# A change to a kernel

A Trainium2 kernel in raw Bass. Each change is traced through the code before it is run; then its result is given, and at the end why.

## The inputs

The reference program's inputs, by name, type and shape:

~~~text
x: float32 [64, 64, 256]
cond_1024: float32 [64, 256]
L0_cond_W_qkv: float32 [256, 768]
L0_cond_b_qkv: float32 [768]
L0_cond_W_proj: float32 [256, 256]
L0_cond_b_proj: float32 [256]
L0_cond_W_fc1: float32 [256, 1024]
L0_cond_b_fc1: float32 [1024]
L0_cond_W_fc2: float32 [1024, 256]
L0_cond_b_fc2: float32 [256]
L0_cond_W_ada: float32 [256, 1536]
L0_cond_b_ada: float32 [1536]
L1_cond_w_proj: float32 [512, 256]
L1_cond_b_proj: float32 [512]
L1_cond_rms_weight: float32 [256]
~~~

## The kernel

This version passes the check below. Parts that the changes do not touch are left out, as marked.

~~~python
from contextlib import ExitStack
import concourse.bass as bass
from concourse import mybir
F32 = mybir.dt.float32
F32R = mybir.dt.float32r
BF16 = mybir.dt.bfloat16
ALU = mybir.AluOpType
ACT = mybir.ActivationFunctionType
AX = mybir.AxisListType
P = 128
BATCH, SEQ, D = 64, 64, 256
HEADS = 16
HD = D // HEADS
HID = 1024
TOK = 512
NB = TOK // SEQ
TILES = BATCH * SEQ // TOK
NS = TOK // P
KC = D // P
FC = HID // P
PAIRS = HEADS // 2
NI = PAIRS // KC
VW = HD + 1
# ... lines 24 to 29 stand in the diff
class Ring:
    def __init__(self, banks, filled, emptied, order, absent):
        self.banks, self.sem_filled, self.sem_emptied = banks, filled, emptied
# ... lines 33 to 46 left out
    def bank(self, name, turn):
        return self.banks[self.place(name, turn)[0]]
    def free(self, name, turn):
        b, before = self.place(name, turn)
        return self.sem_emptied[b], before
    def filled(self, name, turn):
        b, before = self.place(name, turn)
        return self.sem_filled[b], before + 1
    def emptied(self, name, turn):
        b, before = self.place(name, turn)
        return self.sem_emptied[b], before + 1
    def signal_filled(self, name, turn):
        return self.sem_filled[self.place(name, turn)[0]], 1
    def signal_emptied(self, name, turn):
        return self.sem_emptied[self.place(name, turn)[0]], 1
def wait(eng, sem, value):
    if isinstance(value, int) and value <= 0:
        return
    eng.wait_ge(sem, value)
# ... lines 66 to 69 left out
def build(nc, x, cT, c, w_qkv, bT_qkv, b_v, w_proj, b_proj, w_fc1, bT_fc1, w_fc2, b_fc2, w_ada, bT_ada,
          b_ada, w1T, b1, rms_w, ident, fold, select, out):
    with ExitStack() as ctx:
        def sb(name, shape, dt=F32):
# ... lines 74 to 83 stand in the diff
        bv = sb("bv", [P, D])
        bp = sb("bp", [P, D])
        b2 = sb("b2", [P, D])
        idn = sb("idn", [P, P])
        fld = sb("fld", [P, SEQ])
        sel = sb("sel", [P, NI, P], F32R)
# ... lines 90 to 108 stand in the diff
        gate1 = sb("gate1", [P, NS, D])
        st1 = sb("st1", [P, NS, 6])
        mv1 = sb("mv1", [P, NS, 2])
        ve1 = sb("ve1", [P, NS])
# ... lines 113 to 133 stand in the diff
        st2 = sb("st2", [P, NS, 6])
# ... lines 135 to 152 stand in the diff
        gb = [ctx.enter_context(nc.psum_tensor(f"gb{i}", [P, TOK], F32)) for i in range(2)]
        tb = [ctx.enter_context(nc.psum_tensor(f"tb{i}", [P, TOK], F32)) for i in range(2)]
        fc1_names = [f"fc1_{j}" for j in range(FC)]
        gemm = Ring(gb, [sem(f"gemm_filled{i}") for i in range(2)], [sem(f"gemm_emptied{i}") for i in range(2)],
                    ["q0", "k0", "q1", "k1", "v0", "v1", *fc1_names, "fc2_0", "fc2_1", "proj0", "proj1"],
                    {-1: ("",), 0: ("fc",), TILES: ("q", "k", "v", "proj")})
        misc = Ring(tb, [sem(f"misc_filled{i}") for i in range(2)], [sem(f"misc_emptied{i}") for i in range(2)],
# ... lines 160 to 166 left out
        weights_in = sem("weights_in")
        mlp_weights_in = sem("mlp_weights_in")
# ... lines 169 to 171 left out
        zeros_set = sem("zeros_set")
        scratch_out = sem("scratch_out")
        x_in_ready = sem("x_in_ready")
        mod1_in = sem("mod1_in")
        gate1_in = sem("gate1_in")
        mod2_in = sem("mod2_in")
        vec2_in = sem("vec2_in")
        x_res_ready = sem("x_res_ready")
# ... lines 180 to 185 stand in the diff
        parts_out = [sem(f"parts_out_{n}{c}") for c in range(KC) for n in "qk"]
        stacks_in = [sem(f"stacks_in{c}") for c in range(KC)]
# ... lines 188 to 190 left out
        attn_gated = sem("attn_gated")
        x1_ready = sem("x1_ready")
# ... lines 193 to 199 stand in the diff
        msq_ready = sem("msq_ready")
        rms_ready = sem("rms_ready")
# ... lines 202 to 205 left out
        def turns(eng, body):
            body(0, attn=True, mlp=False, late=False, more=True)
            body(1, attn=True, mlp=True, late=False, more=True)
            with eng.Fori(2, TILES - 1) as t:
                body(t, attn=True, mlp=True, late=True, more=True)
# ... lines 211 to 223 stand in the diff
                sp.dma_start(dst[:], src).then_inc(cond_in, 16)
            for k, g in enumerate((2, 5)):
                sp.dma_start(bada[:, k, :], b_ada[:, g * D:(g + 1) * D].partition_broadcast(BATCH).rearrange(
                    "p a f -> p (a f)")).then_inc(cond_in, 16)
            sp.dma_start(bc[:], b1.partition_broadcast(BATCH).rearrange("p a f -> p (a f)")).then_inc(cond_in, 16)
            sp.dma_start(rmsw[:], rms_w.partition_broadcast(BATCH).rearrange("p a f -> p (a f)")).then_inc(cond_in, 16)
            sp.dma_start(x_in[:], x_v[0]).then_inc(x_in_ready, 16)
            for dst, src in ((idn, ident), (fld, fold), (sel32, select), (bqk, bT_qkv), (b1T, bT_fc1)):
# ... lines 232 to 245 stand in the diff
            def store(tile, k):
                sp.wait_ge(y_ready, tile * 2 + k + 1)
                sp.dma_start(row(out_v, tile)[:, 2 * k:2 * k + 2, :], xo[:, 2 * k:2 * k + 2, :]
                             ).then_inc(y_stored[k], 16)
            def body(t, attn, mlp, late, more):
# ... lines 251 to 273 left out
                if more:
                    sp.wait_ge(hn1_ready, (t + 1) * NS)
                    sp.wait_ge(x_res_ready, t + 1)
                    sp.dma_start(x_in[:], row(x_v, t + 1)).then_inc(x_in_ready, 16)
# ... lines 278 to 283 stand in the diff
                                     row(scr_v, u)[h, :, 1:4, :].partition_broadcast(SEQ)).then_inc(vec2_in, 16)
                    store(u, 0)
                if more:
                    sp.wait_ge(attn_gated, (t + 1) * 2)
# ... lines 288 to 294 left out
        def _(pe):
# ... lines 296 to 305 left out
            for n, g in enumerate((2, 5)):
                for k in range(KC):
                    last = mm(gb[1][0:BATCH, n * D:(n + 1) * D], sil[:, k, :], Wada[:, k, g * D:(g + 1) * D],
# ... lines 309 to 312 left out
            for k in range(KC):
                last = nc.tensor.transpose(tb[0][:, k * BATCH:(k + 1) * BATCH], cq[:, k * P:(k + 1) * P],
                                           idn[0:BATCH, 0:BATCH])
            last.then_inc(prep_pe, 1)
            pe.wait_ge(prep, PREP_CQT)
            for k in range(KC):
# ... lines 319 to 325 stand in the diff
                wait(pe, *misc.free(name, t))
                for s in range(NS):
# ... lines 328 to 349 stand in the diff
                st = name.startswith("sT")
                wait(pe, *logit.free(name, t))
# ... lines 352 to 358 stand in the diff
                        tk = slice(b * SEQ, (b + 1) * SEQ)
                        for i in range(NI):
                            head = 2 * (c * NI + i) + j
                            last = mm(lg[j * SEQ:(j + 1) * SEQ, i, tk], stat[0:ST, head, tk], mov[0:ST, head, tk],
                                      start=(not st), stop=True, skip_group_check=True)
                last.then_inc(*logit.signal_filled(name, t))
            def turn_max(c, t):
# ... lines 366 to 368 left out
                for b in range(NB):
                    last = mm(misc.bank(n, t)[0:4 * NI, b * SEQ:(b + 1) * SEQ],
# ... lines 371 to 373 left out
            def rows_of_next(turn):
                pe.wait_ge(hn1_ready, (turn + 2) * NS)
                to_features("h1_0", turn, hn)
                to_features("h1_1", turn, hn)
            rows_of_next(-1)
            def body(t, attn, mlp, late, more):
# ... lines 380 to 394 stand in the diff
                    to_features("h2_1", t, hn)
                if attn:
# ... lines 397 to 422 stand in the diff
                    pe.wait_ge(*gemm.emptied("v1", t))
                    for n in ("pv0", "pv1", "pv2", "pv3"):
                        wait(pe, *misc.free(n, t))
                        for bb in range(2):
                            b = 2 * int(n[2]) + bb
                            for p in range(PAIRS):
                                last = mm(misc.bank(n, t)[bb * SEQ:(bb + 1) * SEQ, p * 2 * VW:(p + 1) * 2 * VW],
# ... lines 430 to 449 stand in the diff
            act.wait_ge(cond_in, COND_ALL)
            nc.scalar.activation(sg[:], cTs[:], ACT.Exp, scale=-1.0).then_inc(prep_act, 1)
            act.wait_ge(consts_in, CONSTS_ALL)
            nc.scalar.mul(bqk_s[:], bqk[:], SCALE).then_inc(prep_act, 1)
            act.wait_ge(prep_act, 2)
# ... lines 455 to 477 stand in the diff
                    if c == 0 and not (isinstance(t, int) and t == 0):
                        act.wait_ge(*misc.filled("pv2", u))
                        act.wait_ge(*misc.filled("pv3", u))
                    nc.scalar.activation(pT[:, c * NI:(c + 1) * NI, :], lg[:], ACT.Exp
                                         ).then_inc(*logit.signal_emptied(f"sT{c}", t))
# ... lines 483 to 496 stand in the diff
                    squares(w, 1)
# ... lines 498 to 503 stand in the diff
                    max_rows(0)
                if mlp:
                    gelu(fc1_names[3:5])
# ... lines 507 to 509 left out
                if mlp:
                    gelu(fc1_names[5:7])
                if attn:
                    probabilities(1)
# ... lines 514 to 524 stand in the diff
                    squares(u, 0)
            turns(act, body)
        @block.vector
        def _(dve):
            v = nc.vector
            steps = [0]
            def link(ins):
                steps[0] += 1
                ins.then_inc(prep, 1)
# ... lines 534 to 543 stand in the diff
            link(v.memset(ones[:], 1.0))
            dve.wait_ge(cond_in, COND_ALL)
# ... lines 546 to 582 left out
            link(v.tensor_copy(tok_vec[:, 3, :], emb[:, D:2 * D]))
            assert steps[0] == PREP_TOK
# ... lines 585 to 590 stand in the diff
                    last = v.bn_stats(st[:, s, :], src[:, s, :])
                last.then_inc(step, 1)
                dve.wait_ge(step, base + 1)
                v.memset(waited[:], 0.0)
                for s in range(NS):
                    last = v.bn_aggr(mv[:, s, :], st[:, s, :])
                last.then_inc(step, 1)
                dve.wait_ge(step, base + 2)
                v.tensor_scalar(ve[:], mv[:, :, 1], eps, None, ALU.add).then_inc(step, 1)
                dve.wait_ge(rstd, t + 1)
# ... lines 601 to 613 stand in the diff
                v.tensor_tensor(dst[:, 2 * h:2 * h + 2, :], gemm.bank(name, t)[:].rearrange("p (s f) -> p s f", s=2),
                                bias[:].unsqueeze(1).broadcast_to([P, 2, D]), ALU.add
                                ).then_inc(*gemm.signal_emptied(name, t))
            def ln1(t):
                dve.wait_ge(x_in_ready, (t + 1) * 16)
# ... lines 619 to 648 stand in the diff
                                    negate=True).then_inc(*logit.signal_emptied(f"s{c}", t))
                    dve.wait_ge(*logit.emptied(f"s{c}", t))
# ... lines 651 to 654 left out
                    dve.wait_ge(nmax_step, t * 4 + 2 * c + 2)
                    for j, r in halves_of:
# ... lines 657 to 662 stand in the diff
                        last = v.scalar_tensor_tensor(xo[:, s, :], xo[:, s, :], rms[:, s:s + 1], vec2[:, s, 1, :],
# ... lines 664 to 671 stand in the diff
                    for n in ("v0", "v1"):
                        dve.wait_ge(*gemm.filled(n, t))
                        halves_of = ((0, slice(0, SEQ)), (1, slice(SEQ, P)))
                        for h, r in halves_of:
                            for j, to in halves_of:
                                last = v.tensor_tensor(
                                    v2[to, :, :, j, 0:HD].rearrange("p (a h) q d -> p a h q d", h=2)[
                                        :, 2 * int(n[1]):2 * int(n[1]) + 2, h, :, :],
                                    gemm.bank(n, t)[r, :].rearrange("p (a q j d) -> p a q j d", a=2, j=2, d=HD)[
                                        :, :, :, j, :],
# ... lines 682 to 701 stand in the diff
                        dve.wait_ge(*misc.filled(n, t))
# ... lines 703 to 715 left out
                if attn:
                    dve.wait_ge(*misc.filled("oT0", t))
# ... lines 718 to 737 stand in the diff
                pool.wait_ge(*gemm.emptied(name, turn))
# ... lines 739 to 752 stand in the diff
                def mean_square(tile, k):
                    s = slice(2 * k, 2 * k + 2)
                    pool.wait_ge(ssq_ready, tile * NS + 2 * k + 2)
                    g.tensor_tensor(msq[:, s], ssq[:, s], epss[:, s], ALU.add).then_inc(msq_ready, 1)
                    pool.wait_ge(msq_ready, tile * 2 + k + 1)
                    power(msq[:, s], rms[:, s], rms_ready)
                def shift_rows(tile, k):
# ... lines 760 to 789 stand in the diff
           L0_cond_W_fc2, L0_cond_b_fc2, L0_cond_W_ada, L0_cond_b_ada, L1_cond_w_proj, L1_cond_b_proj,
# ... lines 791 to 794 left out
    def chunks(w):
        w = np.asarray(w)
        return w.reshape(-1, P, w.shape[1]).transpose(1, 0, 2)
    def columns(b):
        return np.asarray(b).reshape(-1, P).T
# ... lines 800 to 839 left out
~~~

## The check

Each version is built for the chip and then run in the instruction-level simulator with its race detector on. The run must end, and the outputs must be finite and agree with the reference within bounds. A version can fail by a data race, a semaphore race, a deadlock, NaN or inf, wrong values, a read of memory that it has not written, or a refusal by the build. The simulator fills memory that was never written with NaN and refuses most reads of bytes that still belong to an earlier tile. The race detector takes semaphore waits and drains, with what follows from them, as order. Queue order serves between TensorE's matmuls and transposes, except in the row-tile case below; on another engine it does not order a compute instruction's write after an earlier compute instruction's read, whatever the distance. It also counts as data races, when nothing orders them, two engines on one PSUM bank and 32-partition quadrant, reads included; two matmuls from different row tiles of one tiling mode into one bank and quadrant; and two Pool instructions in which different Q7 cores both read or both write the same 16 partitions, the cores being counted from each operand's start partition. A wait on an engine's compute instruction covers its earlier compute instructions. Most reads of SBUF or PSUM bytes last written under another tensor's name are refused, padding included.

## Change 1, to the kernel above

~~~diff
--- before.py
+++ after.py
@@ -24,6 +24,8 @@
 NPR = 6
 Q_RUNS, K_RUNS = ((0, 3, 0, 0), (3, 2, 1, 0), (5, 1, 2, 0)), ((0, 3, 0, 1), (3, 2, 0, 1), (5, 1, 0, 0))
 ST = HD * NPR
+QK = ("q0", "k0", "q1", "k1")
+WHOLE = 4
 LN_EPS, RMS_EPS, Q_EPS = 1e-6, 1e-6, 1e-5
 ROUND = 1.5 * 2.0**23
 SCALE = float(HD) ** -0.5
@@ -74,10 +76,10 @@
             return ctx.enter_context(nc.sbuf_tensor(name, shape, dt))
         def sem(name):
             return ctx.enter_context(nc.semaphore(name))
-        Wqkv = sb("Wqkv", [P, KC, 3 * D])
+        Wqkv = [sb(f"Wqkv_{n}", [P, KC, 3 * D], F32R) for n in ("hi", "lo")]
         Wp = sb("Wp", [P, KC, D])
-        W1 = sb("W1", [P, KC, HID])
-        W2 = sb("W2", [P, FC, D])
+        W1 = [sb(f"W1_{n}", [P, KC, HID], F32R) for n in ("hi", "lo")]
+        W2 = [sb(f"W2_{n}", [P, FC, D], F32R) for n in ("hi", "lo")]
         bqk = sb("bqk", [P, 4])
         bqk_s = sb("bqk_s", [P, 4])
         b1T = sb("b1T", [P, FC])
@@ -90,19 +92,9 @@
         halves = sb("halves", [P, NS])
         epss = sb("epss", [P, NS])
         waited = sb("waited", [P, 1])
-        cTs = sb("cTs", [P, KC, BATCH])
-        sil = sb("sil", [P, KC, BATCH])
-        sg = sb("sg", [P, KC, BATCH])
         badaT = sb("badaT", [P, 8])
-        bada = sb("bada", [BATCH, 2, D])
-        cb = sb("cb", [BATCH, D])
-        cq = sb("cq", [BATCH, D])
-        cqT = sb("cqT", [P, KC, BATCH])
         cst = sb("cst", [BATCH, 4])
         wst = sb("wst", [P, 4])
-        ones = sb("ones", [P, P])
-        mod_all = sb("mod_all", [P, TILES, 8, NB])
-        tok_vec = sb("tok_vec", [BATCH, 4, D])
         x_in = sb("x_in", [P, NS, D])
         x_res = sb("x_res", [P, NS, D])
         mod1 = sb("mod1", [P, 4, NB])
@@ -113,21 +105,23 @@
         rs1 = sb("rs1", [P, NS])
         hn = sb("hn", [P, NS, D])
         hS = sb("hS", [P, KC, TOK])
-        hT1 = sb("hT1", [P, KC, TOK])
-        qk32 = sb("qk32", [P, 2 * KC, TOK])
-        qparts = sb("qparts", [P, KC, 3, TOK], BF16)
-        kparts = sb("kparts", [P, KC, 3, TOK], BF16)
+        hT1 = [sb(f"hT1_{n}", [P, KC, TOK], F32R) for n in ("hi", "lo")]
+        whole = sb("whole", [P, WHOLE, TOK])
         qst = sb("qst", [P, HEADS, TOK], BF16)
         kst = sb("kst", [P, HEADS, TOK], BF16)
-        rd = sb("rd", [P, TOK])
         v2 = sb("v2", [P, NB, PAIRS, 2, VW])
         nmax = sb("nmax", [P, KC, NI, NB])
         nmaxU = sb("nmaxU", [P, KC, NB, 2, NI, 2])
-        nmaxT = sb("nmaxT", [P, KC, TOK], F32R)
         pT = sb("pT", [P, PAIRS, TOK])
         rden = sb("rden", [P, NS, HEADS])
-        o = sb("o", [P, NS, D])
-        oT = sb("oT", [P, KC, TOK])
+        parts = pT[:, 0:6, :].bitcast(BF16).rearrange("p a (x n) -> p (a x) n", x=2)
+        qparts = parts[:, 0:6, :].rearrange("p (c a) n -> p c a n", c=KC)
+        kparts = parts[:, 6:12, :].rearrange("p (c a) n -> p c a n", c=KC)
+        rd = pT[:, 6, :]
+        sq = pT[:, 7, :].rearrange("p (s f) -> p s f", f=D)
+        oT = hS
+        o = hn
+        hw = hn[:].rearrange("p s f -> p (s f)").rearrange("p (k n) -> p k n", k=KC)
         x1 = sb("x1", [P, NS, D])
         mod2 = sb("mod2", [P, 4, NB])
         vec2 = sb("vec2", [P, NS, 3, D])
@@ -135,18 +129,28 @@
         mv2 = sb("mv2", [P, NS, 2])
         ve2 = sb("ve2", [P, NS])
         rs2 = sb("rs2", [P, NS])
-        hT2 = sb("hT2", [P, KC, TOK])
-        gT = sb("gT", [P, FC, TOK])
+        hT2 = [sb(f"hT2_{n}", [P, KC, TOK], F32R) for n in ("hi", "lo")]
+        gT = [sb(f"gT_{n}", [P, FC, TOK], F32R) for n in ("hi", "lo")]
+        nmaxT = gT[1][0:4 * NI, FC - KC:FC, :]
         xo = sb("xo", [P, NS, D])
-        sq = sb("sq", [P, NS, D])
         ssq = sb("ssq", [P, NS])
         msq = sb("msq", [P, NS])
         rms = sb("rms", [P, NS])
-        Wada = gT[:, 0:6, :].rearrange("p a b -> p (a b)").rearrange("p (k n) -> p k n", k=KC)
+        Wada = qst[:, 0:12, :].bitcast(F32).rearrange("p a b -> p (a b)").rearrange("p (k n) -> p k n", k=KC)
         Wc, Wcq = pT[:, 0:KC, :], pT[:, KC:2 * KC, :]
         sel32 = pT[:, 4, :].rearrange("p (i q) -> p i q", i=NI)
         emb, bc, rmsw = pT[0:BATCH, 5, :], pT[0:BATCH, 6, :], pT[0:BATCH, 7, 0:D]
+        tok_vec = o[0:BATCH, :, :]
+        cTs, sil, sg, cqT = (whole[:, 0, k * P:(k + 1) * P].rearrange("p (k b) -> p k b", k=KC) for k in range(4))
+        ones = whole[:, 1, 0:P]
+        mod_all = whole[:, 2, :].rearrange("p (t v b) -> p t v b", t=TILES, v=8)
+        bada, cb, cq = x1[0:BATCH, 0:2, :], x1[0:BATCH, 2, :], x1[0:BATCH, 3, :]
+        Wqkv32 = kst[:, 0:6, :].bitcast(F32).rearrange("p a b -> p (a b)").rearrange("p (k n) -> p k n", k=KC)
+        flat = vec2[:].rearrange("p s v f -> p (s v f)")
+        W1_32 = flat[:, 0:KC * HID].rearrange("p (k n) -> p k n", k=KC)
+        W2_32 = [flat[:, KC * HID:].rearrange("p (k n) -> p k n", n=D), xo]
         scr = nc.dram_tensor("scr", (BATCH, 4, D), F32, kind="Internal").ap()
+        scr_mod = nc.dram_tensor("scr_mod", (P, TILES, 8, NB), F32, kind="Internal").ap()
         scr_qk = [[nc.dram_tensor(f"scr_{n}{c}", (P, NPR, TOK), BF16, kind="Internal").ap() for n in "qk"]
                   for c in range(KC)]
         lg = ctx.enter_context(nc.psum_tensor("lg", [P, NI, TOK], F32))
@@ -180,6 +184,8 @@
         ln1_step = sem("ln1_step")
         ln1_rstd = sem("ln1_rstd")
         hn1_ready = sem("hn1_ready")
+        hw1_ready = sem("hw1_ready")
+        hT1_hi = sem("hT1_hi")
         hT1_ready = sem("hT1_ready")
         parts_step = sem("parts_step")
         parts_ready = sem("parts_ready")
@@ -193,7 +199,13 @@
         ln2_step = sem("ln2_step")
         ln2_rstd = sem("ln2_rstd")
         hn2_ready = sem("hn2_ready")
+        hw2_ready = sem("hw2_ready")
+        hT2_hi = sem("hT2_hi")
         hT2_ready = sem("hT2_ready")
+        g_hi = sem("g_hi")
+        g_ready = sem("g_ready")
+        w_hi = sem("w_hi")
+        w_ready = sem("w_ready")
         mlp_gated = sem("mlp_gated")
         x2_ready = sem("x2_ready")
         ssq_ready = sem("ssq_ready")
@@ -211,13 +223,16 @@
             body(TILES - 1, attn=True, mlp=True, late=True, more=False)
             body(TILES, attn=False, mlp=True, late=True, more=False)
             body(TILES + 1, attn=False, mlp=False, late=True, more=False)
+        mlp_splits = [(W1_32[:, k, :], (W1[0][:, k, :], W1[1][:, k, :])) for k in range(KC)] + [
+            (W2_32[k][:], (W2[0][:, k * FC // 2:(k + 1) * FC // 2, :], W2[1][:, k * FC // 2:(k + 1) * FC // 2, :]))
+            for k in range(2)]
         x_v = x.rearrange("(t s p) f -> t p s f", s=NS, p=P)
         out_v = out.rearrange("(t s p) f -> t p s f", s=NS, p=P)
         scr_v = scr.rearrange("(t s h) v f -> t h s v f", s=NS, h=2)
         def mods(t, v):
             if isinstance(t, int):
-                return mod_all[:, t, v:v + 4, :]
-            return mod_all[:, bass.ds(t, 1), v:v + 4, :].squeeze(1)
+                return scr_mod[:, t, v:v + 4, :]
+            return scr_mod[:, bass.ds(t, 1), v:v + 4, :].squeeze(1)
         @block.sync
         def _(sp):
             for dst, src in ((cTs, cT), (cb, c), (Wada, w_ada), (Wc, w1T), (badaT, bT_ada)):
@@ -232,14 +247,16 @@
                 sp.dma_start(dst[:], src).then_inc(consts_in, 16)
             for dst, src in ((bv, b_v), (bp, b_proj), (b2, b_fc2)):
                 sp.dma_start(dst[:], src.partition_broadcast(P).rearrange("p a f -> p (a f)")).then_inc(consts_in, 16)
-            sp.dma_start(Wqkv[:], w_qkv).then_inc(weights_in, 16)
+            sp.dma_start(Wqkv32[:], w_qkv).then_inc(weights_in, 16)
             sp.dma_start(Wp[:], w_proj).then_inc(weights_in, 16)
-            sp.dma_start(W1[:], w_fc1).then_inc(mlp_weights_in, 16)
-            sp.dma_start(W2[:], w_fc2).then_inc(mlp_weights_in, 16)
+            sp.dma_start(W1_32[:], w_fc1).then_inc(mlp_weights_in, 16)
+            for k, half in enumerate(W2_32):
+                sp.dma_start(half[:], w_fc2[:, k * FC // 2:(k + 1) * FC // 2, :]).then_inc(mlp_weights_in, 16)
             sp.wait_ge(prep, PREP_TOK)
             sp.dma_start(scr, tok_vec[:]).then_inc(scratch_out, 16)
-            sp.dma_start(mod1[:], mod_all[:, 0, 0:4, :]).then_inc(mod1_in, 16)
-            sp.wait_ge(scratch_out, 16)
+            sp.dma_start(scr_mod, mod_all).then_inc(scratch_out, 16)
+            sp.wait_ge(scratch_out, 32)
+            sp.dma_start(mod1[:], mods(0, 0)).then_inc(mod1_in, 16)
             for h in range(2):
                 sp.dma_start(gate1[h * SEQ:(h + 1) * SEQ, :, :], scr_v[0, h, :, 0, :].partition_broadcast(SEQ)
                              ).then_inc(gate1_in, 16)
@@ -278,6 +295,8 @@
                     sp.wait_ge(hT1_ready, (t + 1) * KC)
                     sp.dma_start(mod1[:], mods(t + 1, 0)).then_inc(mod1_in, 16)
                 if mlp:
+                    if isinstance(u, int) and u == 0:
+                        sp.wait_ge(w_ready, W_SPLITS)
                     wait(sp, y_ready, u * 2)
                     for h in range(2):
                         sp.dma_start(vec2[h * SEQ:(h + 1) * SEQ, :, :, :],
@@ -319,7 +338,6 @@
                 last = mm(lg[0:BATCH, 0, :], cqT[:, k, :], Wcq[:, k, :], start=(k == 0), stop=(k == KC - 1))
             last.then_inc(prep_pe, 1)
             pe.wait_ge(prep, PREP_ALL)
-            pe.wait_ge(weights_in, 32)
             pe.wait_ge(zeros_set, ZEROS_ALL)
             def to_features(name, t, src):
                 c = int(name[-1])
@@ -328,22 +346,36 @@
                     last = nc.tensor.transpose(misc.bank(name, t)[:, s * P:(s + 1) * P],
                                                src[:, s, c * P:(c + 1) * P], idn[:])
                 last.then_inc(*misc.signal_filled(name, t))
-            def fc1(names, t, u):
+            def product(dst, stationary, moving, chunks):
+                pairs = ((0, 0), (0, 1), (1, 0))
+                for k in range(chunks):
+                    for n, (a, b) in enumerate(pairs):
+                        last = mm(dst, stationary(a, k), moving(b, k), start=(k == 0 and n == 0),
+                                  stop=(k == chunks - 1 and n == len(pairs) - 1))
+                return last
+            def columns_out(name, t, w, col, src):
+                wait(pe, *gemm.free(name, t))
+                product(gemm.bank(name, t)[:], lambda a, k: w[a][:, k, col:col + P], lambda b, k: src[b][:, k, :], KC
+                        ).then_inc(*gemm.signal_filled(name, t))
+            def fc1(names, t):
                 for n in names:
-                    j = int(n[4:])
-                    wait(pe, *gemm.free(n, t))
-                    for k in range(KC):
-                        last = mm(gemm.bank(n, t)[:], W1[:, k, j * P:(j + 1) * P], hT2[:, k, :],
-                                  start=(k == 0), stop=(k == KC - 1))
-                    last.then_inc(*gemm.signal_filled(n, t))
-            def rows_out(name, t, src, w, chunks):
+                    columns_out(n, t, W1, int(n[4:]) * P, hT2)
+            def rows_out(name, t, src, w, col, chunks):
                 h = int(name[-1])
                 wait(pe, *gemm.free(name, t))
                 for s in range(2):
                     tok = (2 * h + s) * P
-                    for k in range(chunks):
-                        last = mm(gemm.bank(name, t)[:, s * D:(s + 1) * D], src[:, k, tok:tok + P], w[:, k, :],
-                                  start=(k == 0), stop=(k == chunks - 1))
+                    last = product(gemm.bank(name, t)[:, s * D:(s + 1) * D], lambda a, k: src[a][:, k, tok:tok + P],
+                                   lambda b, k: w[b][:, k, col:col + D], chunks)
+                last.then_inc(*gemm.signal_filled(name, t))
+            def project(name, t):
+                h = int(name[-1])
+                wait(pe, *gemm.free(name, t))
+                for s in range(2):
+                    tok = (2 * h + s) * P
+                    for k in range(KC):
+                        last = mm(gemm.bank(name, t)[:, s * D:(s + 1) * D], oT[:, k, tok:tok + P], Wp[:, k, :],
+                                  start=(k == 0), stop=(k == KC - 1))
                 last.then_inc(*gemm.signal_filled(name, t))
             def logits(name, t):
                 c = int(name[-1])
@@ -352,7 +384,7 @@
                 if st:
                     pe.wait_ge(*misc.emptied(f"max{c}", t))
                     for i in range(NI):
-                        mm(lg[:, i, :], sel[:, i, :], nmaxT[:, c, :], start=True, stop=False, skip_group_check=True)
+                        mm(lg[:, i, :], sel[0:4 * NI, i, :], nmaxT[:, c, :], start=True, stop=False, skip_group_check=True)
                 stat, mov = (kst, qst) if st else (qst, kst)
                 for j in range(2):
                     for b in range(NB):
@@ -380,15 +412,10 @@
                 u = t - 1
                 if attn:
                     pe.wait_ge(hT1_ready, (t + 1) * KC)
-                    for n in ("q0", "k0", "q1", "k1"):
-                        col = (D if n[0] == "k" else 0) + int(n[1]) * P
-                        wait(pe, *gemm.free(n, t))
-                        for k in range(KC):
-                            last = mm(gemm.bank(n, t)[:], Wqkv[:, k, col:col + P], hT1[:, k, :],
-                                      start=(k == 0), stop=(k == KC - 1))
-                        last.then_inc(*gemm.signal_filled(n, t))
-                    rows_out("v0", t, hT1, Wqkv[:, :, 2 * D:3 * D], KC)
-                    rows_out("v1", t, hT1, Wqkv[:, :, 2 * D:3 * D], KC)
+                    for n in QK:
+                        columns_out(n, t, Wqkv, (D if n[0] == "k" else 0) + int(n[1]) * P, hT1)
+                    rows_out("v0", t, hT1, Wqkv, 2 * D, KC)
+                    rows_out("v1", t, hT1, Wqkv, 2 * D, KC)
                 if mlp:
                     pe.wait_ge(hn2_ready, (u + 1) * NS)
                     to_features("h2_0", t, hn)
@@ -397,26 +424,26 @@
                     pe.wait_ge(stacks_in[0], (t + 1) * STACK_LOADS)
                     logits("s0", t)
                 if mlp:
-                    pe.wait_ge(mlp_weights_in, 32)
+                    pe.wait_ge(w_ready, W_SPLITS)
                     pe.wait_ge(hT2_ready, (u + 1) * KC)
-                    fc1(fc1_names[0:3], t, u)
+                    fc1(fc1_names[0:3], t)
                 if attn:
                     pe.wait_ge(stacks_in[1], (t + 1) * STACK_LOADS)
                     logits("s1", t)
                     turn_max(0, t)
                 if mlp:
-                    fc1(fc1_names[3:5], t, u)
+                    fc1(fc1_names[3:5], t)
                 if attn:
                     turn_max(1, t)
                     logits("sT0", t)
                 if mlp:
-                    fc1(fc1_names[5:7], t, u)
+                    fc1(fc1_names[5:7], t)
                 if attn:
                     logits("sT1", t)
                 if more:
                     rows_of_next(t)
                 if mlp:
-                    fc1(fc1_names[7:8], t, u)
+                    fc1(fc1_names[7:8], t)
                 if attn:
                     pe.wait_ge(*logit.emptied("sT1", t))
                     pe.wait_ge(*gemm.emptied("v0", t))
@@ -430,20 +457,22 @@
                                           pT[:, p, b * SEQ:(b + 1) * SEQ],
                                           v2[:, b, p, :, :].rearrange("p j e -> p (j e)"), start=True, stop=True)
                         last.then_inc(*misc.signal_filled(n, t))
+                if mlp:
+                    pe.wait_ge(g_ready, (u + 1) * FC)
+                    rows_out("fc2_0", t, gT, W2, 0, FC)
+                if attn:
                     pe.wait_ge(*misc.emptied("pv2", t))
                     pe.wait_ge(*misc.emptied("pv3", t))
                     to_features("oT0", t, o)
                     to_features("oT1", t, o)
                 if mlp:
-                    pe.wait_ge(*gemm.emptied(f"fc1_{FC - 2}", t))
-                    pe.wait_ge(*gemm.emptied(f"fc1_{FC - 1}", t))
-                    rows_out("fc2_0", t, gT, W2, FC)
-                    rows_out("fc2_1", t, gT, W2, FC)
-                if attn:
+                    rows_out("fc2_1", t, gT, W2, 0, FC)
+                if attn:
+                    pe.wait_ge(weights_in, 32)
                     pe.wait_ge(*misc.emptied("oT0", t))
                     pe.wait_ge(*misc.emptied("oT1", t))
-                    rows_out("proj0", t, oT, Wp, KC)
-                    rows_out("proj1", t, oT, Wp, KC)
+                    project("proj0", t)
+                    project("proj1", t)
             turns(pe, body)
         @block.scalar
         def _(act):
@@ -455,23 +484,24 @@
             def squares(tile, k):
                 act.wait_ge(x2_ready, tile * 2 + k + 1)
                 for s in (2 * k, 2 * k + 1):
-                    nc.scalar.activation(sq[:, s, :], xo[:, s, :], ACT.Square, scale=float(D) ** -0.5,
+                    nc.scalar.activation(sq[:, s % 2, :], xo[:, s, :], ACT.Square, scale=float(D) ** -0.5,
                                          accum_out=ssq[:, s:s + 1]).then_inc(ssq_ready, 1)
             def body(t, attn, mlp, late, more):
                 u, w = t - 1, t - 2
                 def queries_keys(n):
                     c = int(n[1])
                     act.wait_ge(*gemm.filled(n, t))
-                    if n[0] == "q":
-                        ins = nc.scalar.activation(qk32[:, c, :], gemm.bank(n, t)[:], ACT.Identity,
-                                                   bias=bqk_s[:, c:c + 1], scale=SCALE)
-                    else:
-                        ins = nc.scalar.activation(qk32[:, KC + c, :], gemm.bank(n, t)[:], ACT.Identity,
-                                                   bias=bqk[:, KC + c:KC + c + 1])
+                    for dst in (whole[:, QK.index(n), :], (kparts if n[0] == "k" else qparts)[:, c, 0, :]):
+                        if n[0] == "q":
+                            ins = nc.scalar.activation(dst, gemm.bank(n, t)[:], ACT.Identity,
+                                                       bias=bqk_s[:, c:c + 1], scale=SCALE)
+                        else:
+                            ins = nc.scalar.activation(dst, gemm.bank(n, t)[:], ACT.Identity,
+                                                       bias=bqk[:, KC + c:KC + c + 1])
                     ins.then_inc(*gemm.signal_emptied(n, t))
                 def max_rows(c):
                     act.wait_ge(*misc.filled(f"max{c}", t))
-                    nc.scalar.copy(nmaxT[0:4 * NI, c, :], misc.bank(f"max{c}", t)[0:4 * NI, :]
+                    nc.scalar.copy(nmaxT[:, c, :], misc.bank(f"max{c}", t)[0:4 * NI, :]
                                    ).then_inc(*misc.signal_emptied(f"max{c}", t))
                 def probabilities(c):
                     act.wait_ge(*logit.filled(f"sT{c}", t))
@@ -483,14 +513,14 @@
                 def gelu(names):
                     for n in names:
                         j = int(n[4:])
+                        if j >= WHOLE:
+                            act.wait_ge(g_ready, u * FC + j - WHOLE + 1)
+                        elif attn:
+                            act.wait_ge(parts_ready, t * 4 + j + 1)
                         act.wait_ge(*gemm.filled(n, t))
-                        nc.scalar.activation(gT[:, j, :], gemm.bank(n, t)[:], ACT.Gelu_apprx_tanh,
+                        nc.scalar.activation(whole[:, j % WHOLE, :], gemm.bank(n, t)[:], ACT.Gelu_apprx_tanh,
                                              bias=b1T[:, j:j + 1]).then_inc(*gemm.signal_emptied(n, t))
                 if attn:
-                    wait(act, x1_ready, t * 2)
-                    act.wait_ge(x_in_ready, (t + 1) * 16)
-                    nc.scalar.copy(x_res[:], x_in[:]).then_inc(x_res_ready, 1)
-                    wait(act, parts_ready, t * 4)
                     queries_keys("q0")
                     queries_keys("k0")
                 if late:
@@ -498,6 +528,9 @@
                 if attn:
                     queries_keys("q1")
                     queries_keys("k1")
+                    wait(act, x1_ready, t * 2)
+                    act.wait_ge(x_in_ready, (t + 1) * 16)
+                    nc.scalar.copy(x_res[:], x_in[:]).then_inc(x_res_ready, 1)
                 if mlp:
                     gelu(fc1_names[0:3])
                 if attn:
@@ -514,11 +547,10 @@
                 if mlp:
                     gelu(fc1_names[7:8])
                 if attn:
+                    if more:
+                        act.wait_ge(hT1_ready, (t + 2) * KC)
                     for c in range(KC):
                         act.wait_ge(*misc.filled(f"oT{c}", t))
-                        if c == 0 and not (isinstance(t, int) and t == 0):
-                            act.wait_ge(*gemm.filled("proj0", u))
-                            act.wait_ge(*gemm.filled("proj1", u))
                         nc.scalar.copy(oT[:, c, :], misc.bank(f"oT{c}", t)[:]
                                        ).then_inc(*misc.signal_emptied(f"oT{c}", t))
                 if mlp:
@@ -534,10 +566,9 @@
                 dve.wait_ge(prep, steps[0])
             v.memset(v2[:], 0.0).then_inc(zeros_set, 1)
             v.memset(nmaxU[:], 0.0).then_inc(zeros_set, 1)
-            v.memset(nmaxT[:].bitcast(F32), 0.0).then_inc(zeros_set, 1)
             v.memset(halves[:], -0.5).then_inc(zeros_set, 1)
             v.memset(epss[:], RMS_EPS).then_inc(zeros_set, 1)
-            dve.wait_ge(zeros_set, 5)
+            dve.wait_ge(zeros_set, 4)
             v.memset(v2[0:SEQ, :, :, 0, HD:VW], 1.0).then_inc(zeros_set, 1)
             v.memset(v2[SEQ:P, :, :, 1, HD:VW], 1.0).then_inc(zeros_set, 1)
             link(v.memset(wst[:], 0.0))
@@ -585,6 +616,13 @@
             dve.wait_ge(consts_in, CONSTS_ALL)
             link(v.tensor_copy(sel[:], sel32[:]))
             assert steps[0] == PREP_ALL
+            dve.wait_ge(weights_in, 32)
+            for k in range(KC):
+                v.tensor_copy(Wqkv[0][:, k, :], Wqkv32[:, k, :]).then_inc(w_hi, 1)
+            for k in range(KC):
+                dve.wait_ge(w_hi, k + 1)
+                v.tensor_tensor(Wqkv[1][:, k, :], Wqkv32[:, k, :], Wqkv[0][:, k, :], ALU.subtract
+                                ).then_inc(w_ready, 1)
             def normalise(t, src, st, mv, ve, rs, dst, step, rstd, ready, eps):
                 base = t * 3
                 for s in range(NS):
@@ -601,13 +639,22 @@
                 for s in range(NS):
                     v.tensor_scalar(dst[:, s, :], src[:, s, :], mv[:, s, 0:1], rs[:, s:s + 1], ALU.subtract, ALU.mult
                                     ).then_inc(ready, 1)
-            def scale_columns(name, t, mod, dst):
-                c = int(name[-1])
-                dve.wait_ge(*misc.filled(name, t))
-                v.tensor_tensor(dst[:, c, :].rearrange("p (b n) -> p b n", b=NB),
-                                misc.bank(name, t)[:].rearrange("p (b n) -> p b n", b=NB),
-                                mod[:, KC + c, :].unsqueeze(2).broadcast_to([P, NB, SEQ]), ALU.mult
-                                ).then_inc(*misc.signal_emptied(name, t))
+            def columns(stage, tile, turn, mod, dst, his, whole_ready, ready):
+                for c in range(KC):
+                    dve.wait_ge(*misc.filled(f"{stage}_{c}", turn))
+                    v.tensor_tensor(hS[:, c, :].rearrange("p (b n) -> p b n", b=NB),
+                                    misc.bank(f"{stage}_{c}", turn)[:].rearrange("p (b n) -> p b n", b=NB),
+                                    mod[:, KC + c, :].unsqueeze(2).broadcast_to([P, NB, SEQ]), ALU.mult
+                                    ).then_inc(*misc.signal_emptied(f"{stage}_{c}", turn))
+                for c in range(KC):
+                    dve.wait_ge(*misc.emptied(f"{stage}_{c}", turn))
+                    v.tensor_tensor(dst[0][:, c, :].rearrange("p (b n) -> p b n", b=NB),
+                                    hS[:, c, :].rearrange("p (b n) -> p b n", b=NB),
+                                    mod[:, c, :].unsqueeze(2).broadcast_to([P, NB, SEQ]), ALU.add).then_inc(his, 1)
+                dve.wait_ge(his, (tile + 1) * KC)
+                for c in range(KC):
+                    dve.wait_ge(whole_ready, tile * KC + c + 1)
+                    v.tensor_tensor(dst[1][:, c, :], hw[:, c, :], dst[0][:, c, :], ALU.subtract).then_inc(ready, 1)
             def rows_in(name, t, bias, dst):
                 h = int(name[-1])
                 dve.wait_ge(*gemm.filled(name, t))
@@ -619,30 +666,29 @@
                 normalise(t, x_in, st1, mv1, ve1, rs1, hn, ln1_step, ln1_rstd, hn1_ready, LN_EPS)
             def columns_of_next(turn):
                 dve.wait_ge(mod1_in, (turn + 2) * 16)
-                wait(dve, hT2_ready, turn * KC)
-                scale_columns("h1_0", turn, mod1, hS)
-                scale_columns("h1_1", turn, mod1, hS)
-            dve.wait_ge(scratch_out, 16)
+                columns("h1", turn + 1, turn, mod1, hT1, hT1_hi, hw1_ready, hT1_ready)
+            dve.wait_ge(scratch_out, 32)
             ln1(0)
             columns_of_next(-1)
             def body(t, attn, mlp, late, more):
                 u, w = t - 1, t - 2
                 def split(n):
                     c = int(n[1])
-                    src = qk32[:, (KC if n[0] == "k" else 0) + c, :]
+                    src = whole[:, QK.index(n), :]
                     dst = (kparts if n[0] == "k" else qparts)[:, c, :, :]
-                    done = t * 16 + 4 * ("q0", "k0", "q1", "k1").index(n)
+                    done = t * 8 + 2 * QK.index(n)
                     dve.wait_ge(*gemm.emptied(n, t))
-                    wait(dve, stacks_in[c], t * STACK_LOADS)
-                    v.tensor_copy(dst[:, 0, :], src).then_inc(parts_step, 1)
+                    v.tensor_tensor(rd[:], src, dst[:, 0, :], ALU.subtract).then_inc(parts_step, 1)
                     dve.wait_ge(parts_step, done + 1)
-                    v.tensor_tensor(rd[:], src, dst[:, 0, :], ALU.subtract).then_inc(parts_step, 1)
+                    v.tensor_copy(dst[:, 1, :], rd[:]).then_inc(parts_step, 1)
                     dve.wait_ge(parts_step, done + 2)
-                    v.tensor_copy(dst[:, 1, :], rd[:]).then_inc(parts_step, 1)
-                    dve.wait_ge(parts_step, done + 3)
-                    v.tensor_tensor(dst[:, 2, :], rd[:], dst[:, 1, :], ALU.subtract).then_inc(parts_step, 1)
-                    dve.wait_ge(parts_step, done + 4)
-                    v.memset(waited[:], 0.0).then_inc(parts_ready, 1)
+                    v.tensor_tensor(dst[:, 2, :], rd[:], dst[:, 1, :], ALU.subtract).then_inc(parts_ready, 1)
+                def rest(names):
+                    for n in names:
+                        j = int(n[4:])
+                        dve.wait_ge(g_hi, u * FC + j + 1)
+                        v.tensor_tensor(gT[1][:, j, :], whole[:, j % WHOLE, :], gT[0][:, j, :], ALU.subtract
+                                        ).then_inc(g_ready, 1)
                 def maxima(c):
                     dve.wait_ge(*logit.filled(f"s{c}", t))
                     v.tensor_reduce(nmax[:, c, :, :], lg[:].rearrange("p i (b m) -> p i b m", b=NB), AX.X, ALU.max,
@@ -657,6 +703,10 @@
                         last = v.tensor_tensor(nmaxU[r, c, :, 1, :, j], nmax[r, c, :, :].rearrange("p i b -> p b i"),
                                                nmaxU[r, c, :, 0, :, j], ALU.subtract)
                     last.then_inc(nmaxU_ready, 1)
+                def mlp_weights():
+                    for k, (src, w) in enumerate(mlp_splits):
+                        dve.wait_ge(w_hi, KC + k + 1)
+                        v.tensor_tensor(w[1], src, w[0], ALU.subtract).then_inc(w_ready, 1)
                 def scale_rows(tile, k):
                     dve.wait_ge(rms_ready, tile * 2 + k + 1)
                     for s in (2 * k, 2 * k + 1):
@@ -664,8 +714,20 @@
                                                       ALU.mult, ALU.mult)
                     last.then_inc(ys_ready, 1)
                 if attn:
-                    for n in ("q0", "k0", "q1", "k1"):
-                        split(n)
+                    split("q0")
+                    split("k0")
+                if mlp:
+                    dve.wait_ge(x1_ready, (u + 1) * 2)
+                    normalise(u, x1, st2, mv2, ve2, rs2, hn, ln2_step, ln2_rstd, hn2_ready, LN_EPS)
+                if late:
+                    scale_rows(w, 1)
+                if attn:
+                    split("q1")
+                    split("k1")
+                if mlp:
+                    dve.wait_ge(mod2_in, (u + 1) * 16)
+                    columns("h2", u, t, mod2, hT2, hT2_hi, hw2_ready, hT2_ready)
+                if attn:
                     if not (isinstance(t, int) and t == 0):
                         dve.wait_ge(*misc.filled("pv2", u))
                         dve.wait_ge(*misc.filled("pv3", u))
@@ -682,20 +744,24 @@
                                     bv[r, :].rearrange("p (q j d) -> p q j d", j=2, d=HD)[:, :, j, :].unsqueeze(1)
                                     .broadcast_to([SEQ, 2, PAIRS, HD]), ALU.add)
                         last.then_inc(*gemm.signal_emptied(n, t))
-                if late:
-                    scale_rows(w, 1)
-                if mlp:
-                    dve.wait_ge(mod2_in, (u + 1) * 16)
-                    if attn:
-                        dve.wait_ge(hT1_ready, (t + 1) * KC)
-                    scale_columns("h2_0", t, mod2, hS)
-                    scale_columns("h2_1", t, mod2, hS)
                 if attn:
                     maxima(0)
+                if mlp:
+                    rest(fc1_names[0:2])
+                if attn:
                     maxima(1)
+                if mlp:
+                    rest(fc1_names[2:4])
+                if attn and not mlp:
+                    mlp_weights()
                 if more:
                     ln1(t + 1)
+                if mlp:
+                    rest(fc1_names[4:7])
+                if more:
                     columns_of_next(t)
+                if mlp:
+                    rest(fc1_names[7:8])
                 if attn:
                     for k, n in enumerate(("pv0", "pv1", "pv2", "pv3")):
                         heads = misc.bank(n, t)[:, 0:HEADS * VW].rearrange("p (h e) -> p h e", e=VW)
@@ -718,20 +784,18 @@
                     dve.wait_ge(*misc.filled("oT1", t))
                     rows_in("proj0", t, bp, o)
                     rows_in("proj1", t, bp, o)
-                    dve.wait_ge(x1_ready, (t + 1) * 2)
-                    normalise(t, x1, st2, mv2, ve2, rs2, hn, ln2_step, ln2_rstd, hn2_ready, LN_EPS)
             turns(dve, body)
         @block.gpsimd
         def _(pool):
             g = nc.gpsimd
             def power(src, dst, ready):
                 g.tensor_tensor(dst, src, halves[:, 0:src.shape[1]], ALU.pow).then_inc(ready, 1)
-            def shift_columns(t, mod, mod_in, src, dst, stage, turn, ready):
+            def shift_columns(t, mod, mod_in, stage, turn, ready):
                 pool.wait_ge(mod_in, (t + 1) * 16)
                 for c in range(KC):
                     pool.wait_ge(*misc.emptied(f"{stage}_{c}", turn))
-                    g.tensor_tensor(dst[:, c, :].rearrange("p (b n) -> p b n", b=NB),
-                                    src[:, c, :].rearrange("p (b n) -> p b n", b=NB),
+                    g.tensor_tensor(hw[:, c, :].rearrange("p (b n) -> p b n", b=NB),
+                                    hS[:, c, :].rearrange("p (b n) -> p b n", b=NB),
                                     mod[:, c, :].unsqueeze(2).broadcast_to([P, NB, SEQ]), ALU.add).then_inc(ready, 1)
             def gate_and_add(k, t, name, turn, acc, gate, gated, res, dst, ready):
                 s = slice(2 * k, 2 * k + 2)
@@ -739,14 +803,13 @@
                 g.tensor_tensor(acc[:, s, :], acc[:, s, :], gate[:, s, :], ALU.mult).then_inc(gated, 1)
                 pool.wait_ge(gated, t * 2 + k + 1)
                 g.tensor_tensor(dst[:, s, :], res[:, s, :], acc[:, s, :], ALU.add).then_inc(ready, 1)
-            def next_columns(turn):
+            def next_rstd(turn):
                 pool.wait_ge(ln1_step, (turn + 2) * 3)
                 power(ve1[:], rs1[:], ln1_rstd)
-                if not (isinstance(turn, int) and turn < 0):
-                    pool.wait_ge(*gemm.filled("v0", turn))
-                    pool.wait_ge(*gemm.filled("v1", turn))
-                shift_columns(turn + 1, mod1, mod1_in, hS, hT1, "h1", turn, hT1_ready)
+            def next_columns(turn):
+                shift_columns(turn + 1, mod1, mod1_in, "h1", turn, hw1_ready)
             pool.wait_ge(zeros_set, ZEROS_ALL)
+            next_rstd(-1)
             next_columns(-1)
             def body(t, attn, mlp, late, more):
                 u, w = t - 1, t - 2
@@ -760,30 +823,50 @@
                     s = slice(2 * k, 2 * k + 2)
                     pool.wait_ge(ys_ready, tile * 2 + k + 1)
                     g.tensor_tensor(xo[:, s, :], xo[:, s, :], vec2[:, s, 2, :], ALU.add).then_inc(y_ready, 1)
+                def first_parts(names):
+                    for n in names:
+                        j = int(n[4:])
+                        pool.wait_ge(*gemm.emptied(n, t))
+                        g.tensor_tensor(gT[0][:, j, :], whole[:, j % WHOLE, :], whole[:, j % WHOLE, :], ALU.max
+                                        ).then_inc(g_hi, 1)
+                if mlp:
+                    pool.wait_ge(ln2_step, (u + 1) * 3)
+                    power(ve2[:], rs2[:], ln2_rstd)
                 if late:
                     mean_square(w, 1)
                     shift_rows(w, 1)
                 if mlp:
-                    shift_columns(u, mod2, mod2_in, hS, hT2, "h2", t, hT2_ready)
+                    shift_columns(u, mod2, mod2_in, "h2", t, hw2_ready)
+                    first_parts(fc1_names[0:4])
+                elif attn:
+                    pool.wait_ge(mlp_weights_in, 48)
+                    for src, w in mlp_splits:
+                        g.tensor_tensor(w[0], src, src, ALU.max).then_inc(w_hi, 1)
+                if more:
+                    next_rstd(t)
+                if mlp:
+                    first_parts(fc1_names[4:7])
                 if more:
                     next_columns(t)
+                if mlp:
+                    first_parts(fc1_names[7:8])
                 if mlp:
                     pool.wait_ge(vec2_in, (u + 1) * 32)
                     gate_and_add(0, u, "fc2_0", t, xo, vec2[:, :, 0, :], mlp_gated, x1, xo, x2_ready)
                     mean_square(u, 0)
                     gate_and_add(1, u, "fc2_1", t, xo, vec2[:, :, 0, :], mlp_gated, x1, xo, x2_ready)
-                    shift_rows(u, 0)
                 if attn:
                     pool.wait_ge(gate1_in, (t + 1) * 32)
                     pool.wait_ge(x_res_ready, t + 1)
                     gate_and_add(0, t, "proj0", t, o, gate1, attn_gated, x_res, x1, x1_ready)
                     gate_and_add(1, t, "proj1", t, o, gate1, attn_gated, x_res, x1, x1_ready)
-                    pool.wait_ge(ln2_step, (t + 1) * 3)
-                    power(ve2[:], rs2[:], ln2_rstd)
+                if mlp:
+                    shift_rows(u, 0)
             turns(pool, body)
+W_SPLITS = 2 * KC + 2
 STACK_LOADS = 32
 PREP_WABS, PREP_SILU, PREP_CQ, PREP_CQT, PREP_TOK, PREP_ALL = 3, 6, 13, 19, 27, 28
-ZEROS_ALL = 7
+ZEROS_ALL = 6
 COND_ALL, CONSTS_ALL = 16 * 9, 16 * 8
 MOD_COLS = [g * D + k * P for g in (0, 1, 3, 4) for k in range(KC)]
 def kernel(x, cond_1024, L0_cond_W_qkv, L0_cond_b_qkv, L0_cond_W_proj, L0_cond_b_proj, L0_cond_W_fc1, L0_cond_b_fc1,
~~~

### Trace

1. Hunks in order.
 - Constants: QK and WHOLE=4 appear.
 - Tensors: Wqkv, W1, W2, hT1, hT2 and gT become hi/lo F32R pairs. `whole` replaces qk32. qparts, kparts, rd and sq become views of pT, `oT = hS`, `o = hn`, `hw` views hn, nmaxT views gT[1]. The preparation buffers move onto qst, kst, whole, x1, hn, vec2 and xo. scr_mod is a new DRAM tensor.
 - Semaphores: hw1/hw2_ready, hT1/hT2_hi, g_hi, g_ready, w_hi, w_ready.
 - SP: staged weight loads, scr_mod store, w_ready wait before vec2.
 - PE: `product` with three terms; `project` for Wp; sel cut to 16 rows; fc2_0 moved ahead of oT.
 - ACT: each q/k is written twice; gelu goes to `whole`; x_res copy moves; oT waits on hT1_ready.
 - DVE: nmaxT memset removed, weight splits, `columns`, `rest`, ln2 moved into the next turn.
 - Pool: shift into hw, first_parts, weight hi parts, reordered rstd.
 - ZEROS_ALL 7 to 6.

2. Space in bytes per partition, with NI = 8/2 = 4. Weights: 12288+2048+16384+16384 = 47104. bv, bp, b2, idn, fld, sel: 3072+512+256+2048 = 5888. Small constants: 164. x_in, x_res, gate1, hn, hS: 20480. ln1 statistics with mod1: 288. hT1 and whole: 16384. qst and kst: 32768. v2: 8704. nmax and nmaxU: 1280. pT: 16384. rden: 256. x1, mod2, vec2: 16512. ln2 statistics: 160. hT2: 8192. gT: 32768. xo and three small ones: 4144. The sum is 211476 against 224-16, about 208 KiB, the figure the Trainium skill gives for SBUF. It fits by about 1.2 KB.

3. View shapes. Wada takes 12·512·2 = 12288 bytes = 2·1536 fp32. Wqkv32 takes 6144 bytes = 2·768 fp32. flat holds 3072 values: W1_32 uses 2048 and W2_32[0] the other 1024 = 4·256; xo is the second half. mod_all is 8·8·8 = 512, one row of whole. All agree.

4. Does `ZEROS_ALL = 6` match? Four memsets, then two ones-memsets on v2: 6. `W_SPLITS = 2*KC+2` = 6: two from Wqkv, four from mlp_splits. mlp_weights_in: three loads, 48. All three counts close.

5. Can Pool's w_hi increments meet DVE's early waits `w_hi, k + 1`? Pool reaches them after `next_columns(-1)`, which waits on DVE's emptied h1, and that follows the Wqkv splits. Closed. PE needs the lo parts of Wqkv before q0: `hT1_ready` is raised by DVE after those splits, and a wait covers earlier instructions.

6. vec2 and xo as staging. SP waits `w_ready, W_SPLITS` at u == 0 before overwriting vec2. DVE writes xo in turn 1 after gemm.filled fc2_0, and PE waited on w_ready before that. Closed.

7. nmaxT in gT[1][0:16, 6:8]. sT0 reads row 6 and sT1 row 7. PE issues sT0, fc1[5:7], sT1, fc1_7, so `rest` of 6 and of 7 each follow, through gelu and first_parts, the read they overwrite. The next max_rows waits on a PE matmul issued after the previous fc2. Sound.

8. whole slots. gelu j<4 waits `parts_ready, t*4+j+1`; j≥4 waits `g_ready, u*FC + j-WHOLE+1`, so gelu 4 needs rest 0, which DVE issues before maxima(1) and which needs only gelu 0. No cycle shows. The next q0 lies behind fc2's `g_ready, (u+1)*FC`.

9. tok_vec lies in hn. SP stores it and mod_all; DVE waits `scratch_out, 32` before ln1(0) writes hn. Closed.

10. hw lies in hn too, and hn is what PE transposes. `hw = hn[:].rearrange("p s f -> p (s f)").rearrange("p (k n) -> p k n", k=KC)` has n = 1024/2 = 512, so hw[:, 0, :] is hn[:, 0:2, :] whole, and hw[:, 1, :] is hn[:, 2:4, :]. The split is by token block, whereas the transposes split by feature: `src[:, s, c * P:(c + 1) * P]` for every s. Hence h1_1 reads hn[:, 0, 128:256] and hn[:, 1, 128:256], bytes of hw[:, 0, :].

11. May Pool write hw[:, 0, :] before h1_1 has been read? Trace turn -1.
 PE: `to_features("h1_0", turn, hn)`, signal filled h1_0, then `to_features("h1_1", turn, hn)`.
 DVE in `columns`, c=0: wait filled h1_0, multiply into hS[:, 0, :], signal emptied h1_0; only then does it wait for filled h1_1.
 Pool in `shift_columns`: `pool.wait_ge(mod_in, (t + 1) * 16)`, then for c=0 `pool.wait_ge(*misc.emptied(f"{stage}_{c}", turn))`, then the tensor_tensor into hw[:, 0, :].
 The chain is PE h1_0, DVE multiply 0, Pool write. The four h1_1 transposes come after h1_0 in PE order and nothing on this chain waits for them.

12. Could something else supply the order? mod1_in is a DMA semaphore that does not follow PE's transposes. `next_rstd(-1)` waits on ln1_step, which precedes hn itself. The misc ring's `free` wait holds PE back, not Pool; whichever bank h1_1 uses, emptied h1_0 needs only h1_0. The full function is printed. The suspicion stands: a Pool write and a PE read of hn[:, 0:2, 128:256], unordered. The 00-overview page of the Trainium skill says engines run independently and meet only through semaphores. For c=1 the wait on emptied h1_1 covers all transposes, so only c=0 is open.

13. Does it recur? For turn t, first_parts(fc1[4:7]) before next_columns waits on matmuls that precede rows_of_next on PE, so the same hole remains. Stage h2 has the same shape: emptied h2_0 releases hw[:, 0, :] while h2_1 may still read hn.

14. Other hn reuse. ln2 waits x1_ready, which follows o's last read. The pv writes into o come after DVE's own read of hw; the ordering waits there stand in left-out lines 703-715, so nothing is concluded.

15. oT in hS. ACT waits `hT1_ready, (t+2)*KC` before writing, and h2 columns follow x1_ready, hence the projection. Closed.

16. Weighing. Space, counts, slots and staging hold. The missing order between PE's h1_1 reads and Pool's first hw write exists already in the prologue and on every schedule, whatever the actual timing, since the detector goes by waits. No earlier fault shows. A data race is forecast.

Verdict before the run: it fails with a data race (chance of passing: 7 in 100).

### Result

The version was refused by the build.

~~~text
AssertionError: tensor_tensor on nc.gpsimd: max with in0 dt.float32, in1 dt.float32 and out dt.float32r has no Pool-engine datapath: with a floating-point out the Pool engine runs only pow, or add, subtract and mult on floating-point inputs (neuron-cc: NCC_IBIR766 "the Pool engine only supports pow/add/subtract/mult for float TensorTensor", or NCC_IXCG966 / NCC_IXCG083 when in0 is a 32- or 64-bit integer); use nc.vector.tensor_tensor
  line 788, in build: @block.gpsimd
  line 865, in _: turns(pool, body)
  line 219, in turns: body(0, attn=True, mlp=False, late=False, more=True)
  line 844, in body: g.tensor_tensor(w[0], src, src, ALU.max).then_inc(w_hi, 1)
~~~

## Trying a fix

The message names line 844, `g.tensor_tensor(w[0], src, src, ALU.max)`: float32 inputs, a float32r output and `max`. In a `tensor_tensor` with a floating-point output Pool runs only pow, add, subtract and mult. The change added this line in turn 0 to round the MLP weights. `first_parts` makes the same slip with `gT[0]`. Each computes max(x, x) only to obtain x rounded to float32r, so a repair can supply a rounding copy on Pool with its increment kept; `tensor_copy` does that in place. The refusal also hid the race of steps 10 to 13: `hw[:, 0, :]` covers all features of `hn[:, 0:2, :]`, while emptied h1_0 or h2_0 leaves the second group of transposes unordered. Pool must wait for the last emptied signal before its first write. That wait belongs in `shift_columns`, which serves both stages.

~~~diff
--- before.py
+++ after.py
@@ -793,6 +793,6 @@
             def shift_columns(t, mod, mod_in, stage, turn, ready):
                 pool.wait_ge(mod_in, (t + 1) * 16)
+                pool.wait_ge(*misc.emptied(f"{stage}_{KC - 1}", turn))
                 for c in range(KC):
-                    pool.wait_ge(*misc.emptied(f"{stage}_{c}", turn))
                     g.tensor_tensor(hw[:, c, :].rearrange("p (b n) -> p b n", b=NB),
                                     hS[:, c, :].rearrange("p (b n) -> p b n", b=NB),
@@ -828,6 +828,5 @@
                         j = int(n[4:])
                         pool.wait_ge(*gemm.emptied(n, t))
-                        g.tensor_tensor(gT[0][:, j, :], whole[:, j % WHOLE, :], whole[:, j % WHOLE, :], ALU.max
-                                        ).then_inc(g_hi, 1)
+                        g.tensor_copy(gT[0][:, j, :], whole[:, j % WHOLE, :]).then_inc(g_hi, 1)
                 if mlp:
                     pool.wait_ge(ln2_step, (u + 1) * 3)
@@ -842,5 +841,5 @@
                     pool.wait_ge(mlp_weights_in, 48)
                     for src, w in mlp_splits:
-                        g.tensor_tensor(w[0], src, src, ALU.max).then_inc(w_hi, 1)
+                        g.tensor_copy(w[0], src).then_inc(w_hi, 1)
                 if more:
                     next_rstd(t)
~~~

Both copies keep their increments, so no count or space total moves. The hoisted wait covers both DVE multiplies, and through them all transposes; DVE waits for Pool's shift only after both multiplies, so no cycle arises. The main risk is that Pool's copy into float32r is refused or rounds otherwise than the matmul expects. Reused buffers whose waits stand in left-out lines may hide another race. Passing is about even. Chance of passing: 52 in 100.

The patched version failed with a data race.

~~~text
RaceCondition: Single-core race (core 0)
WRITE(pT) without proper synchronization with prior op READ(pT) which is DVE instruction #61, but this WRITE is only synchronized with DVE instructions through #60.
Prior Instruction I-3338 : DVE TensorTensor wait:S[parts_step]>=2 out=[dt.bfloat16@pT_set+1024:[[8192, 128], [1, 512]]] in=[dt.float32@pT_set+3072:[[4096, 128], [1, 512]], dt.bfloat16@pT_set+512:[[8192, 128], [1, 512]]] op=AluOpType.subtract  update:S[parts_ready]++1
Current Instruction I-3340 : DVE TensorTensor wait:S[gemm_emptied1]>=1 out=[dt.float32@pT_set+3072:[[4096, 128], [1, 512]]] in=[dt.float32@whole_set+512:[[2048, 128], [1, 512]], dt.bfloat16@pT_set+3072:[[8192, 128], [1, 512]]] op=AluOpType.subtract  update:S[parts_step]++1
~~~

### A second try, on top of the first

The build now accepts both copies and the simulator runs, so the first fault is gone; this race was hidden behind it. Both instructions are DVE subtracts on `rd`, which lies at `pT_set+3072`. I-3338 is the last step of `split("q0")`: it reads `rd`, writes part 2 and raises `parts_ready`. I-3340 is the first step of `split("k0")`: it waits for `gemm_emptied1` and writes `rd` anew. Its newest DVE order comes from `parts_step` at 2, raised by instruction 60, while the read is 61. The change dropped the step that waited for the last subtract before raising `parts_ready`, and DVE's queue does not order a write after an earlier read. The repair waits, before each write of `rd`, for the `parts_ready` count of all earlier splits, `t * 4 + QK.index(n)`, at every boundary and across turns.

~~~diff
--- before.py
+++ after.py
@@ -679,4 +679,5 @@
                     done = t * 8 + 2 * QK.index(n)
                     dve.wait_ge(*gemm.emptied(n, t))
+                    wait(dve, parts_ready, t * 4 + QK.index(n))
                     v.tensor_tensor(rd[:], src, dst[:, 0, :], ALU.subtract).then_inc(parts_step, 1)
                     dve.wait_ge(parts_step, done + 1)
~~~

Each turn raises `parts_ready` four times, in QK order, so the wait counts exactly the earlier splits; the very first value is 0 and `wait` skips it. Only DVE raises this semaphore, earlier in its own program, so no deadlock can follow. The remaining risk is later: the run stopped in turn 0, before the MLP splits, the shared `whole` slots and the views of hn had all been exercised, and some of their waits stand in left-out lines. Chance of passing: 55 in 100.

The patched version passed the check.

The run confirms that both Pool copies build and that, with the wait on `parts_ready`, the whole version passes. The patch cures the fault for the check; nothing was run on a chip. It keeps the change and gives up two overlaps: Pool's first shift with the second group of transposes and multiply, and one split's last subtract with the next write of `rd`. No run tested the hoisted wait alone, so its need rests on the printed waits.

## Why change 1 failed

The rule that decides comes from the build's message: a `tensor_tensor` with `max` and a floating-point output has no datapath on Pool. Before the change nothing of the kind was built: W1, W2 and gT were single float32 tensors without hi parts, and the printed Pool calls used pow, add and mult. The first refused call stands in the `elif attn:` branch of turn 0; `first_parts` would be refused in a later turn.

The runs showed a second fault. By the check's rule, queue order on DVE does not order a write after an earlier read, so a scratch row used again there needs a wait that covers its last reader, or an explicit drain between the two. Before the change each split waited for its four steps, `dve.wait_ge(parts_step, done + 4)`, and the memset after that wait raised `parts_ready`. The change moved that increment onto the last subtract, and the wait on `gemm.emptied` that stands between `split("q0")` and the first write of `split("k0")` does not cover that subtract.

On a chip. The build refuses this version, so no program exists and nothing reaches a chip.

The trace in hindsight. No step tested `ALU.max` as a Pool operation. Step 1 listed "first_parts" and "weight hi parts", and steps 5, 7 and 13 handled only their counts and order. Step 16's "No earlier fault shows" was therefore false. The code printed the engine, the operation, the float32 source and the F32R output. Pool's other printed tensor_tensor calls use only pow, add and mult, which should have raised the question.

No step followed `rd` from one split to the next either. Step 8 used `parts_ready` only for the slots of `whole`, although the diff shows the removed wait.

Steps 10 to 12 described a gap by the printed waits. It was not run alone, since the refusal comes first and the patch closed it together with the refusal. The verdict was right that the version fails, but its data race was the wrong kind of failure, and the race that a run did show was another one. In the patched version `shift_columns` waits for the last emptied count before either write. The byte sum of step 2, 211476, recounts correctly.

To carry over. When a change gives the Pool engine a `tensor_tensor` with a new ALU operation and a floating-point output, check the operation against the list pow, add, subtract, mult before tracing its semaphores, because a build refusal precedes any race. When it also removes a wait on DVE, look for the scratch row whose last read that wait ordered before the next write.
